# A change to a kernel

A Trainium2 kernel in raw Bass. Each change is traced through the code before it is run; then its result is given, and at the end why.

## The inputs

From the reference program:

~~~python
kernel_name = 'mk_hybrid_d1_jaxref_r8_8c681b'
~~~

The reference program's inputs, by name, type and shape:

~~~text
L0_attn_a_x: float32 [16, 256, 128]
L0_attn_a_gamma: float32 [1, 1, 128]
L0_attn_a_beta: float32 [1, 1, 128]
L0_attn_a_w_qkv: float32 [128, 384]
L0_attn_a_w_out: float32 [128, 128]
L0_attn_a_b_out: float32 [128]
L0_attn_b_w_qkv: float32 [384, 128]
L0_attn_b_b_qkv: float32 [384]
L0_attn_b_w_o: float32 [128, 128]
L0_attn_b_b_o: float32 [128]
L0_attn_b_w_iq: float32 [256, 128]
L0_attn_b_b_iq: float32 [256]
L0_attn_b_w_ik: float32 [64, 128]
L0_attn_b_b_ik: float32 [64]
L0_attn_b_w_iw: float32 [4, 128]
L0_attn_b_b_iw: float32 [4]
L0_ffn_Wr: float32 [128, 8]
L0_ffn_br: float32 [8]
L0_ffn_W1: float32 [8, 128, 512]
L0_ffn_b1: float32 [8, 512]
L0_ffn_W2: float32 [8, 512, 128]
L0_ffn_b2: float32 [8, 128]
~~~

## The kernel

This version passes the check below. Parts that the changes do not touch are left out, as marked.

~~~python
from contextlib import ExitStack
import numpy as np
import concourse.bass as bass
from concourse import mybir
F32 = mybir.dt.float32
BF16 = mybir.dt.bfloat16
I32 = mybir.dt.int32
U32 = mybir.dt.uint32
ALU = mybir.AluOpType
ACT = mybir.ActivationFunctionType
AX = mybir.AxisListType
P = 128
B, S, D = 16, 256, 128
C = S // P
T = B * C
TOKENS = B * S
HEADS, DIM_HEAD = 4, 32
IDX_HEADS, IDX_DIM, TOP_K = 4, 64, 32
E, F = 8, 512
FC = F // P
NT = T + E - 1
RAISED = {0: (1,), 1: (2, 3), 2: (4,), 3: (5,), 4: (6,), 5: (7,)}
SHIFTED = {0: (0,), 1: (1,), 2: (2, 3), 3: (4,), 4: (5,), 5: (6,), 6: (7,)}
TURN, HEAD = 8, 8
LIST, EXPERTS = 32, 20
TE_LEN = 48
EARLY = 24
EPS = 1e-5
ROW = 2 * D + 1
NEG = -3.0e38
KEEP_SLOTS, KEEP_ROUTE, KEEP_RANK, KEEP_GATHER, KEEP_STATS, KEEP_START = 22, 28, 8, 44, 14, 12
AHEAD, SLOW = (3, 8), 12
MAGIC = 1.5 * 2.0**30
W1_AT, B1_AT, B2_AT, W2_AT = 0, F, F + FC, F + FC + D
W1_LEN, W_LEN = W2_AT, W2_AT + F
CONSTS = [("ident", P), ("blocks", P), ("ones", P), ("below", P), ("cos", S), ("sin", S), ("jth", TE_LEN),
          ("down", E), ("keep", E * T), ("step", E), ("part", 1)]
FIRST = 3 * P
CONST_AT, CONST_LEN = {}, 0
for _name, _len in CONSTS:
    CONST_AT[_name] = (CONST_LEN, CONST_LEN + _len)
    CONST_LEN += _len
def constant_table():
    half = D // 2
    inv = (1.0 / 10000.0 ** (np.arange(half, dtype=np.float32) / np.float32(half))).astype(np.float32)
    ang = (np.arange(S, dtype=np.float32)[:, None] * inv[None, :]).astype(np.float32)
    cos, sin = np.cos(ang).T, np.sin(ang).T
    rows = np.arange(P)
    t = {
        "ident": np.eye(P),
        "blocks": rows[:, None] // DIM_HEAD == rows[None, :] // DIM_HEAD,
        "below": np.where(rows[:, None] < rows[None, :], 0.0, -1.0),
        "ones": np.ones((P, P)),
        "cos": np.concatenate([cos, cos]),
        "sin": np.concatenate([-sin, sin]),
        "jth": np.broadcast_to(np.arange(TE_LEN) * P, (P, TE_LEN)),
        "down": np.broadcast_to(E - np.arange(E), (P, E)),
        "keep": np.broadcast_to(np.arange(E * T) % T != 0, (P, E * T)),
        "step": np.broadcast_to(np.arange(E) * P, (P, E)),
        "part": rows[:, None],
    }
    return np.concatenate([np.asarray(t[n], np.float32).reshape(P, -1) for n, _ in CONSTS], axis=1)
class Step:
    def __init__(self, base, unroll=1, turn=0):
        self.base, self.unroll, self.turn = base, unroll, turn
    def item(self, lag):
        return self.base - lag + self.unroll * self.turn
    def slot(self, lag, ring):
        return (self.base - lag) % ring
    def lap(self, lag, ring):
        return (self.base - lag) // ring + self.unroll // ring * self.turn
    def on(self, lag, items):
        return not isinstance(self.turn, int) or 0 <= self.base - lag < items
def steps(eng, items, lag, head, unroll, ahead=0):
    turns = (items - ahead - head) // unroll
    for s in range(head):
        yield Step(s)
    with eng.Fori(0, turns) as turn:
        for k in range(unroll):
            yield Step(head + k, unroll, turn)
    for s in range(head + turns * unroll, items + lag):
        yield Step(s)
def after(eng, sem, count):
    if not isinstance(count, int) or count > 0:
        eng.wait_ge(sem, count)
def alone(eng, sem, count, passed):
    if isinstance(count, int):
        after(eng, sem, count)
    else:
        eng.wait_ge(sem, count)
        eng.sem_inc(passed, 1)
def build(nc, x, w_attn, w_idx, w_experts, b1_cols, b2, w_router, cols, b_out, b_o, b_iw, b_r, consts, out):
    with ExitStack() as ctx:
        def sb(name, shape, dt=F32):
            return ctx.enter_context(nc.sbuf_tensor(name, shape, dt))
        def sem(name):
            return ctx.enter_context(nc.semaphore(name))
        def sems(name, n):
            return [sem(f"{name}{i}") for i in range(n)]
        bank = [ctx.enter_context(nc.psum_tensor(f"bank{i}", [P, 512], F32)) for i in range(8)]
        rows_dram = [nc.dram_tensor(f"rows{i}", [TOKENS, ROW], F32, kind="Internal").ap() for i in range(2)]
        x2_dram = nc.dram_tensor("x2", [TOKENS, D], F32, kind="Internal").ap()
        X = sb("X", [P, T, D])
        cst = sb("cst", [P, CONST_LEN])
        WE = sb("WE", [P, E, W_LEN])
        WA = sb("WA", [P, 4 * D])
        WR = sb("WR", [P, E])
        COL = sb("COL", [P, 10])
        WB = sb("WB", [P, 10 * D])
        WVO = sb("WVO", [P, D])
        bout_bc = sb("bout_bc", [P, D])
        bo_bc = sb("bo_bc", [P, D])
        bv_bc = sb("bv_bc", [P, D])
        bv_rep = sb("bv_rep", [P, P])
        biw_bc = sb("biw_bc", [P, IDX_HEADS])
        br_bc = sb("br_bc", [P, E])
        zero = sb("zero", [P, 1])
        exp0 = sb("exp0", [P, 1])
        far = sb("far", [P, 1])
        mhalf = sb("mhalf", [P, 2, T // 4])
        eps = sb("eps", [P, 2 * C])
        xf = [sb(f"xf{i}", [P, C, D]) for i in range(2)]
        xfT = [sb(f"xfT{i}", [P, S]) for i in range(2)]
        stat3 = sb("stat3", [P, C, 6])
        mv3 = [sb(f"mv3_{i}", [P, C, 2]) for i in range(2)]
        vpe3 = sb("vpe3", [P, C])
        rs3 = [sb(f"rs3_{i}", [P, C]) for i in range(2)]
        logits = sb("logits", [P, T, E])
        def const(name):
            a, b = CONST_AT[name]
            return cst[:, a:b]
        ident, ones = const("ident"), const("ones")
        mv1 = sb("mv1", [P, T, 2])
        stat1 = sb("stat1", [P, T, 6])
        v1 = sb("v1", [P, 2, T])
        r1 = sb("r1", [P, 2, T])
        xs = sb("xs", [P, 2, T])
        xa = [sb(f"xa{i}", [P, C, D]) for i in range(2)]
        xaT = [sb(f"xaT{i}", [P, S]) for i in range(4)]
        kneg = [sb(f"kneg{i}", [P, 1]) for i in range(2)]
        ekT = [sb(f"ekT{i}", [P, S]) for i in range(2)]
# ... lines 142 to 158 left out
        pb = sb("pb", [P, E])
        slot_tab = sb("slot_tab", [P, P, T], BF16)
        tile_tab = sb("tile_tab", [P, T, T], BF16)
        col128 = sb("col128", [P, T], BF16)
        tile_of = sb("tile_of", [P, T], BF16)
        place = sb("place", [P, T], BF16)
        oneh_slot = sb("oneh_slot", [P, P, T], BF16)
        is_tile = sb("is_tile", [P, T, T], BF16)
        oneh_tile = sb("oneh_tile", [P, 2, T, T], BF16)
# ... lines 168 to 179 left out
        G_RING = 4
# ... lines 181 to 222 left out
        for n in "ab":
            tails.append({k: sem(f"{n}t_{k}") for k in
                          ("x", "st", "xf", "T", "xfT", "R", "lg") + (("mv", "ve", "rs") if n == "a" else ())} | {
                          "store": sems(f"{n}t_store", 2), "rest": sem(f"{n}t_rest")})
        rt = {k: sem(f"r_{k}") for k in ("v", "sub", "exp", "exp0", "gate", "rank", "tot", "tab", "tiles", "part", "col", "slots",
                                        "inv", "idx", "te", "mask")}
        ffns = [{k: sem(f"f{n}_{k}") for k in
# ... lines 230 to 235 left out
        def xrows(dram, b, lo, hi):
            return dram[bass.ds(b * S, S), lo:hi].rearrange("(c p) d -> p c d", p=P)
        def tiles(b):
            return bass.ds(b * C, C)
        def late(b):
            return bank[2] if isinstance(b, int) and b >= B - 3 and b % 2 else bank[6]
        def loaded(engine, table, at, count, top):
            _, values = nc.values_load_multi_w_load_instructions(
                table[0:1, bass.ds(at, count)], engines=(engine,), min_val=0, max_val=top,
                skip_runtime_bounds_check_because="they were clamped when they were written")
            return values
        def incidences(eng, lag):
            yield from (Step(s) for s in range(NT + lag))
        def opens(st, lag):
            return st.base <= T and ((st.base - HEAD) % TURN == 0 or st.base == lag or st.base == T)
        block = ctx.enter_context(nc.Block())
        @block.sync
        def _(sp):
# ... lines 254 to 272 left out
            def store_rows(n, st, lag, x_of):
                t, dram = tails[n], rows_dram[n]
                b, r = st.item(lag), st.slot(lag, 2)
                sp.wait_ge(t["xf"], b + 1)
                sp.dma_start(xrows(dram, b, 0, D), xf[r][:, :, :]).then_inc(t["store"][r], 16)
                sp.wait_ge(t["x"], b + 1)
                sp.dma_start(xrows(dram, b, D, 2 * D), x_of(b, r)).then_inc(t["store"][r], 16)
            def store_gates(n):
                for k, (lo, hi) in enumerate(((0, EARLY), (EARLY, T))):
                    sp.wait_ge(rt["gate"], 2 * n + k + 1)
                    sp.dma_start(rows_dram[n][lo * P:hi * P, 2 * D:ROW].rearrange("(c p) d -> p c d", p=P),
                                 gate[:, lo:hi].unsqueeze(2), allow_slow_non_contiguous=True).then_inc(tails[n]["rest"], 16)
            for st in steps(sp, B, 0, 4, 2):
                store_rows(0, st, 0, lambda b, r: X[:, tiles(b), :])
# ... lines 287 to 298 left out
        def _(pool):
# ... lines 300 to 302 left out
            pool.memset(mhalf[:, :, :], -0.5).then_inc(c_half, 1)
            pool.iota(slot_tab[:, :, :], [[-1, P], [0, T]], base=-1, channel_multiplier=0,
                      allow_small_or_imprecise_dtypes=True).then_inc(rt["tab"], 1)
            pool.iota(tile_tab[:, :, :], [[1, T], [0, T]], base=0, channel_multiplier=0,
# ... lines 307 to 311 left out
            def deviations(g, lo=0, hi=per):
                cs = slice(g * per + lo, g * per + hi)
                pool.wait_ge(a_var, g + 1)
                pool.tensor_tensor(r1[:, :, cs], v1[:, :, cs], mhalf[:, :, lo:hi], ALU.pow).then_inc(a_pow, 1)
            deviations(0, 0, C)
            deviations(0, C)
            def rstd(t, vpe, mv, rs, b, r):
                pool.wait_ge(t["mv"], b + 1)
                after(pool, t["rs"], b)
                pool.tensor_tensor(vpe[:, :], mv[r][:, :, 1], eps[:, 0:C], ALU.add).then_inc(t["ve"], 1)
                pool.wait_ge(t["ve"], b + 1)
                after(pool, t["xf"] if "xf" in t else t["xb"], b - 1)
                pool.tensor_tensor(rs[r][:, :], vpe[:, :], mhalf[:, 0, 0:C], ALU.pow).then_inc(t["rs"], 1)
            for st in steps(pool, B, 3, 7, 4, ahead=1):
                for g in RAISED.get(st.base, ()):
                    deviations(g)
                if st.on(1, B):
# ... lines 329 to 331 left out
                    pool.tensor_tensor(xres[r][:, :, :], xres[r][:, :, :],
                                       bout_bc[:, :].unsqueeze(1).to_broadcast([P, C, D]), ALU.add).then_inc(a_xres, 1)
                if st.on(3, B):
                    rstd(tails[0], vpe3, mv3, rs3, st.item(3), st.slot(3, 2))
# ... lines 336 to 357 left out
            def gather_x(b):
                r = b % 2
                after(pool, b_["x"][r], 16 * C * (b // 2))
                for c in range(C):
                    t = b * C + c
                    pool.indirect_dma_start(X[:, t, :], None, x2_dram,
                                            bass.IndirectOffsetOnAxis(ap=pidx[:, t:t + 1], axis=0)
                                            ).then_inc(b_["x"][r], 16)
            def inverse_std(u):
                r = u % 2
                lo, hi = (0 if u + 2 < B else C), (2 * C if u >= 2 else C)
                pool.wait_ge(b_["mv"], u + 3)
                after(pool, b_["xb"], min(u + 1, B))
                after(pool, tails[1]["xf"], u - 3)
                pool.tensor_tensor(vpe2[r][:, lo:hi], mv2[r][:, lo:hi, 1], eps[:, lo:hi], ALU.add).then_inc(b_["ve"], 1)
                pool.wait_ge(b_["ve"], u + 3)
                pool.tensor_tensor(rs2[r][:, lo:hi], vpe2[r][:, lo:hi], mhalf[:, 0, lo:hi], ALU.pow).then_inc(b_["rs"], 1)
            def add_heads(b, r, c):
                pool.wait_ge(b_["prt"], C * b + c + 1)
                after(pool, b_["s1"], C * (b - 1))
                pool.tensor_tensor(head_sum[r][:, c, :], part[r][:, c, 0, :], part[r][:, c, 1, :],
                                   ALU.add).then_inc(b_["hs"], 1)
# ... lines 380 to 387 left out
            for s in range(B + 2):
                b, r = s, s % 2
                if b < B:
                    after(pool, tails[1]["xf"], b - 2)
                    pool.wait_ge(b_["pje"], 8 * b + 7)
                    pool.tensor_tensor(qk[r][:, 0:2, :], qk[r][:, 0:2, :], const("cos").unsqueeze(1).to_broadcast([P, 2, S]),
                                       ALU.mult).then_inc(b_["rp"], 1)
                    pool.tensor_tensor(qk[r][:, 2:4, :], qk[r][:, 2:4, :], const("sin").unsqueeze(1).to_broadcast([P, 2, S]),
                                       ALU.mult).then_inc(b_["rp"], 1)
                    add_heads(b, r, 0)
                    pool.wait_ge(b_["rp"], 2 * (b + 1))
                    after(pool, b_["S"], C * (b - 1))
                    pool.tensor_tensor(qr[r][:, :, :], qk[r][:, 0:2, :], qk[r][:, 2:4, :], ALU.add).then_inc(b_["qr"], 1)
                    add_heads(b, r, 1)
                inverse_std(s)
                if b + 3 < B:
                    gather_x(b + 3)
                if b < B:
                    after(pool, tails[1]["xf"], b - 1)
                    pool.wait_ge(b_["xb"], b + 1)
                    pool.tensor_tensor(X[:, b * C:(b + 1) * C, :], X[:, b * C:(b + 1) * C, :],
                                       bo_bc[:, :].unsqueeze(1).to_broadcast([P, C, D]), ALU.add).then_inc(b_["xo"], 1)
            experts_pool(1)
        @block.tensor
        def _(pe):
            def router(n, b, r, where, spare=0):
                t = tails[n]
                pe.wait_ge(t["xfT"], b + 1)
                after(pe, t["lg"], b - spare)
                for c in range(C):
                    mm = pe.matmul(where[:, c * E:(c + 1) * E], xfT[r][:, c * P:(c + 1) * P], WR[:, :], start=True, stop=True)
                mm.then_inc(t["R"], 1)
            def keep_clock(count, where):
                for i in range(count):
                    pe.transpose(where, ident, ident)
            def turn_xf(n, b, r, where, spare=0):
                t = tails[n]
                pe.wait_ge(t["xf"], b + 1)
                after(pe, t["xfT"], b - spare)
                after(pe, t["lg"], b - spare)
                for c in range(C):
                    mm = pe.transpose(where[:, c * P:(c + 1) * P], xf[r][:, c, :], ident)
                mm.then_inc(t["T"], 1)
            pe.wait_ge(ld_c, 48)
            keep_clock(KEEP_START, bank[7][:, 0:P])
            for st in steps(pe, B, 6, 7, 4, ahead=1):
                b, r = st.item(0), st.slot(0, 2)
                if st.on(0, B):
                    pe.wait_ge(a_xa, b + 1)
                    after(pe, a_xaT, b)
                    for c in range(C):
                        mm = pe.transpose(bank[2][:, c * P:(c + 1) * P], xa[r][:, c, :], ident)
                    mm.then_inc(a_T, 1)
                if st.on(1, B):
                    p, q = st.item(1), st.slot(1, 2)
                    pe.wait_ge(a_exp, p + 1)
                    after(pe, a_ek, p)
                    for c in range(C):
                        mm = pe.transpose(bank[5][:, c * P:(c + 1) * P], ekT[q][:, c * P:(c + 1) * P], ident)
                    mm.then_inc(a_ekT, 1)
                if st.on(2, B):
                    p, q = st.item(2), st.slot(2, 2)
                    pe.wait_ge(a_cm, p + 1)
                    pe.matmul(bank[3][:, D:2 * D], cm[q][:, :], WA[:, 3 * D:4 * D], start=True, stop=True).then_inc(a_G, 1)
                if st.base == 6:
                    pe.wait_ge(ld_w, 64)
                if st.base >= B + 2:
                    if st.on(5, B):
                        keep_clock(3, bank[1][:, 0:P])
                        turn_xf(0, st.item(5), st.slot(5, 2), late(st.item(5)), 1)
                if st.on(6, B):
                    router(0, st.item(6), st.slot(6, 2), late(st.item(6))[:, S:S + C * E],
                           int(st.base >= B + 4))
                if st.on(0, B):
                    k = st.slot(0, 4)
                    pe.wait_ge(a_xaT, b + 1)
                    after(pe, a_exp, b)
                    pe.matmul(bank[0][:, 0:S], WA[:, D:2 * D], xaT[k][:, :], start=True, stop=True).then_inc(a_K, 1)
                    after(pe, a_va, b)
                    for c in range(C):
                        mm = pe.matmul(bank[1][:, c * D:(c + 1) * D], xaT[k][:, c * P:(c + 1) * P],
                                       WA[:, 2 * D:3 * D], start=True, stop=True)
                    mm.then_inc(a_V, 1)
                if st.on(2, B):
                    p, q = st.item(2), st.slot(2, 2)
                    pe.wait_ge(a_Gs, p + 1)
                    after(pe, a_Hs, p)
                    pe.matmul(bank[7][:, 0:D], WA[:, 0:D], Gs[q][:, :], start=True, stop=True).then_inc(a_H, 1)
                if st.on(5, B) and st.base < B + 2:
                    turn_xf(0, st.item(5), st.slot(5, 2), bank[6])
                if st.on(1, B):
                    p, q = st.item(1), st.slot(1, 2)
                    pe.wait_ge(a_ek, p + 1)
                    pe.wait_ge(a_va, p + 1)
                    after(pe, a_Gs, p)
                    for c in range(C):
                        mm = pe.matmul(bank[3][:, 0:D], va[q][:, c, :], ek[q][:, c, :], start=(c == 0), stop=(c == C - 1))
                    mm.then_inc(a_ctx, 1)
                if st.on(2, B):
                    p, q = st.item(2), st.slot(2, 2)
                    pe.wait_ge(a_Hs, p + 1)
                    after(pe, tails[0]["x"], p)
                    for c in range(C):
                        mm = pe.matmul(bank[4][:, c * D:(c + 1) * D], xaT[st.slot(2, 4)][:, c * P:(c + 1) * P], Hs[q][:, :],
                                       start=True, stop=True)
                    mm.then_inc(a_out, 1)
            def route_tensor(n):
                keep_clock(KEEP_RANK, bank[1][:, 0:P])
                pe.wait_ge(rt["rank"], n + 1)
                pe.matmul(bank[0][:, 0:E], const("below"), incl[:, :, T - 1], start=True, stop=True)
                pe.matmul(bank[0][:, E:2 * E], ones, incl[:, :, T - 1], start=True, stop=True).then_inc(rt["tot"], 1)
                if n == 0:
                    pe.wait_ge(ld_wb, 48)
                    pe.wait_ge(b_["row"], 1)
                    pe.matmul(bank[3][:, 0:D], bv_rep[:, :], WB[:, 7 * D:8 * D], start=True, stop=True)
                    pe.matmul(bank[4][:, 0:D], WB[:, 8 * D:9 * D], WB[:, 7 * D:8 * D], start=True, stop=True).then_inc(b_["wvo"], 1)
                keep_clock(KEEP_SLOTS, bank[2][:, 0:P])
                pe.wait_ge(rt["part"], n + 1)
                pe.wait_ge(rt["col"], n + 1)
                for c in range(T):
                    if c % (T // 2) == 0:
                        pe.wait_ge(rt["slots"], 2 * n + c // (T // 2) + 1)
                    mm = pe.matmul(bank[1][:, 0:2 * T].rearrange("p (a j) -> p a j", a=2), oneh_slot[:, :, c],
                                   oneh_tile[:, :, :, c], start=(c == 0), stop=(c == T - 1))
                mm.then_inc(rt["inv"], 1)
                keep_clock(KEEP_ROUTE, bank[2][:, 0:P])
            def experts_tensor(n):
                f = ffns[n]
                pe.wait_ge(rt["te"], n + 1)
                for s in range(NT + 2):
                    st = Step(s)
                    if s == 0:
                        tile = loaded(mybir.EngineType.PE, ti, 0, LIST, T - 1)
                        expert = loaded(mybir.EngineType.PE, te, 0, EXPERTS, E - 1)
                    if s - 1 == LIST:
                        tile = loaded(mybir.EngineType.PE, ti, LIST, NT - LIST, T - 1)
                    if s - 2 == EXPERTS:
                        expert = loaded(mybir.EngineType.PE, te, EXPERTS, NT - EXPERTS, E - 1)
                    if st.on(0, T):
                        j, r = st.item(0), st.slot(0, 2)
                        g = st.slot(0, G_RING)
                        pe.wait_ge(f["g"][g], 16 * (st.lap(0, G_RING) + 1))
                        after(pe, f["xgT"], j - 1)
                        pe.transpose(bank[6 + r][:, 0:P], xg[:, j, 0:D], ident).then_inc(f["T"], 1)
                    if st.on(1, NT):
                        j, r = st.item(1), st.slot(1, 2)
                        pe.wait_ge(f["xgT"], min(j + 1, T))
                        pe.wait_ge(f["w1"], j + 1)
                        after(pe, f["hA"], 2 * (j - 1))
                        after(pe, f["hV"], 2 * (j - 1))
                        moving = xgT[:, bass.ds(tile[(s - 1) % LIST], 1), :].rearrange("p a d -> p (a d)")
                        for k in range(FC):
                            mm = pe.matmul(bank[r + 2 * (k // 2)][:, k % 2 * P:(k % 2 + 1) * P],
                                           w1[st.slot(1, 4)][:, k * P:(k + 1) * P], moving, start=True, stop=True)
                            if k % 2:
                                mm.then_inc(f["H"], 1)
                    if st.on(2, NT):
                        j, r = st.item(2), st.slot(2, 2)
                        pe.wait_ge(f["hA"], 2 * (j + 1))
                        pe.wait_ge(f["hV"], 2 * (j + 1))
                        after(pe, f["yb"], j - 1)
                        for k in range(FC):
                            mm = pe.matmul(bank[4 + r][:, 0:D], hT[r][:, k, :],
                                           WE[:, bass.ds(expert[(s - 2) % EXPERTS], 1), W2_AT + k * D:W2_AT + (k + 1) * D
                                              ].rearrange("p a d -> p (a d)"), start=(k == 0), stop=(k == FC - 1))
                        mm.then_inc(f["Y"], 1)
            route_tensor(0)
            experts_tensor(0)
            pe.wait_ge(ffns[0]["y"], NT)
            pe.wait_ge(b_["vo"], 2)
            keep_clock(KEEP_GATHER, bank[4][:, 0:P])
            pe.wait_ge(b_["x"][0], 16 * C)
            keep_clock(KEEP_STATS, bank[4][:, 0:P])
            def turn_rows(b, r):
                pe.wait_ge(b_["xb"], b + 1)
                for c in range(C):
                    mm = pe.transpose(bank[4][:, c * P:(c + 1) * P], xb[r][:, c, :], ident)
                mm.then_inc(b_["T"], 1)
            turn_rows(0, 0)
            for st in (Step(s) for s in range(B + 4)):
                def project(pair):
                    b, r = st.item(0), st.slot(0, 2)
                    after(pe, b_["pje"], 8 * b + 2 * (pair - 1))
                    for i in (2 * pair, 2 * pair + 1):
                        to = bank[2 + pair % 2][:, i % 2 * S:(i % 2 + 1) * S]
                        if i < 7:
                            mm = pe.matmul(to, WB[:, i * D:(i + 1) * D], xbT[r][:, :], start=True, stop=True)
                        else:
                            for c in range(C):
                                mm = pe.matmul(to[:, c * D:(c + 1) * D], xbT[r][:, c * P:(c + 1) * P], WVO[:, :],
                                               start=True, stop=True)
                    mm.then_inc(b_["pj"], 1)
                def turn_probabilities(b, r, c):
                    pe.wait_ge(b_["exp"], C * b + c + 1)
                    for k in range(C):
                        mm = pe.transpose(bank[4][:, c * S + k * P:c * S + (k + 1) * P], pr[r][:, c, k * P:(k + 1) * P], ident)
                    return mm
                def index_scores(c):
                    b, r = st.item(0), st.slot(0, 2)
                    for h in range(IDX_HEADS):
                        lo = IDX_DIM * (h % 2)
                        if h < 2:
                            after(pe, b_["rel"], 2 * (C * b + c - 1) + h + 1)
                        mm = pe.matmul(bank[h % 2][:, h // 2 * S:(h // 2 + 1) * S],
                                       iq[r][lo:lo + IDX_DIM, h // 2, c * P:(c + 1) * P], ik[r][lo:lo + IDX_DIM, :],
                                       start=True, stop=True)
                        if h >= 2:
                            mm.then_inc(b_["idx"], 1)
                if st.on(4, B):
                    after(pe, tails[1]["x"], min(st.item(3) + 1, B) if st.base >= B else st.item(3) + 1)
                    router(1, st.item(4), st.slot(4, 2), bank[7][:, S:S + C * E])
                if st.on(0, B):
                    pe.wait_ge(b_["xbT"], st.item(0) + 1)
                    project(0)
                    project(1)
                    project(2)
                if st.base == B + 1:
                    keep_clock(10, bank[2][:, 0:P])
                if st.on(2, B):
                    b, r = st.item(2), st.slot(2, 2)
                    after(pe, b_["prT"], b)
                if st.on(0, B):
                    project(3)
                if st.on(2, B):
                    turn_probabilities(b, r, 0)
                    turn_probabilities(b, r, 1).then_inc(b_["PT"], 1)
                if st.on(0, B):
                    b, r = st.item(0), st.slot(0, 2)
                    after(pe, tails[1]["xfT"], b - 3)
                    for c in range(C):
                        mm = pe.matmul(bank[5][:, S + c * IDX_HEADS:S + (c + 1) * IDX_HEADS], xbT[r][:, c * P:(c + 1) * P],
                                       WB[:, 9 * D:9 * D + IDX_HEADS], start=True, stop=True)
# ... lines 620 to 653 left out
            def xf_out(n, b, r, where):
                t = tails[n]
                act.wait_ge(t["T"], b + 1)
                after(act, t["R"], b - 1)
                act.activation(xfT[r][:, :], where, ACT.Copy).then_inc(t["xfT"], 1)
            def logits_out(n, b, where):
                t = tails[n]
                act.wait_ge(t["R"], b + 1)
                act.activation(logits[:, tiles(b), :], where.rearrange("p (c e) -> p c e", c=C), ACT.Copy).then_inc(t["lg"], 1)
            def route_exp(n, k):
                lo, hi = ((0, EARLY), (EARLY, T))[k]
                act.wait_ge(rt["sub"], 2 * n + k + 1)
                act.activation(r_b[:, lo:hi, :], r_a[:, lo:hi, :], ACT.Exp).then_inc(rt["exp"], 1)
# ... lines 667 to 716 left out
            def route_scalar(n):
                if n == 0:
                    act.wait_ge(b_["wvo"], 1)
                    act.activation(bv_bc[:, :], bank[3][:, 0:D], ACT.Copy).then_inc(b_["row"], 1)
                    act.activation(WVO[:, :], bank[4][:, 0:D], ACT.Copy).then_inc(b_["vo"], 1)
                act.wait_ge(rt["tiles"], n + 1)
                act.activation(oneh_tile[:, 0, :, :], is_tile[:, :, :], ACT.Copy, scale=const("part")).then_inc(rt["part"], 1)
# ... lines 724 to 729 left out
                def copy_weights(j):
                    if j % LIST == 0:
                        expert[:] = loaded(mybir.EngineType.Activation, te, j, min(LIST, NT - j), E - 1)
                    after(act, f["y"], j - 3)
                    act.activation(w1[j % 4][:, :], WE[:, bass.ds(expert[j % LIST], 1), 0:W1_LEN
                                                       ].rearrange("p a w -> p (a w)"), ACT.Copy).then_inc(f["w1"], 1)
# ... lines 736 to 758 left out
            def normalise_b(st, lag):
                b, r = st.item(lag), st.slot(lag, 2)
                act.wait_ge(b_["nb"], b + 1)
                after(act, b_["T"], b - 1)
                for c in range(C):
                    at = bass.ds(b * C + c, 1)
                    ins = act.activation(xb[r][:, c, :], X[:, at, :].rearrange("p a d -> p (a d)"), ACT.Identity,
                                         scale=rs2[r][:, c:c + 1], bias=nb[r][:, c:c + 1])
                ins.then_inc(b_["xb"], 1)
            def turned(b, r):
                act.wait_ge(b_["T"], b + 1)
                after(act, b_["idx"], 2 * C * (b - 1))
                act.activation(xbT[r][:, :], bank[4][:, 0:S], ACT.Copy).then_inc(b_["xbT"], 1)
# ... lines 772 to 775 left out
                def projected(pair, which=(0, 1)):
                    act.wait_ge(b_["pj"], 5 * b + pair + 1)
                    for i in (2 * pair + w for w in which):
                        src = bank[2 + pair % 2][:, i % 2 * S:(i % 2 + 1) * S]
                        if i == 3:
                            after(act, b_["qr"], b - 1)
                        if i < 7:
                            dst = iq[r][:, i, :] if i < 2 else ik[r][:, :] if i == 2 else qk[r][:, (0, 2, 1, 3)[i - 3], :]
                            act.activation(dst, src, ACT.Identity, bias=COL[:, 2 + i:3 + i]).then_inc(b_["pje"], 1)
                        else:
                            after(act, b_["PV"], C * (b - 2))
                            act.activation(vb[st.slot(0, 3)][:, :, :], src.rearrange("p (c d) -> p c d", c=C), ACT.Copy).then_inc(b_["pje"], 1)
# ... lines 788 to 843 left out
        def _(dve):
            def stats(t, x_of, stat, mv, b, r, free, count):
                spread(t, x_of, stat)
                aggregate(t, stat, mv, b, r, free, count)
            def spread(t, x_of, stat):
                for c in range(C):
                    ins = dve.bn_stats(stat[:, c, :], x_of(c))
                ins.then_inc(t["st"], 1)
            def aggregate(t, stat, mv, b, r, free, count):
                alone(dve, t["st"], b + 1, passed["dve"])
                alone(dve, free, count, passed["dve"])
                for c in range(C):
                    ins = dve.bn_aggr(mv[r][:, c, :], stat[:, c, :])
                ins.then_inc(t["mv"], 1)
            def normalise(t, key, x_of, dst, mv, rs, b, r):
                dve.wait_ge(t["rs"], b + 1)
                dve.wait_ge(t["mv"], b + 1)
                for c in range(C):
                    ins = dve.tensor_scalar(dst[:, c, :], x_of(c), mv[r][:, c, 0:1], rs[r][:, c:c + 1],
                                            ALU.subtract, ALU.mult)
                ins.then_inc(t[key], 1)
            def one_tile(b, c):
                return X[:, bass.ds(b * C + c, 1), :].rearrange("p a d -> p (a d)")
            per = T // 8
            def coefficients(g):
                cs = slice(g * per, (g + 1) * per)
                dve.wait_ge(a_pow, g + 2)
                dve.tensor_scalar(xs[:, 0, cs], r1[:, 0, cs], 1.0, None, ALU.add)
                dve.scalar_tensor_tensor(xs[:, 1, cs], mv1[:, cs, 0], -1.0, r1[:, 0, cs], ALU.mult, ALU.mult).then_inc(a_coef, 1)
            def variances(g):
                cs = slice(g * per, (g + 1) * per)
                dve.wait_ge(ld_x[g // 2], 16)
                for c in range(g * per, (g + 1) * per):
# ... lines 877 to 882 left out
                dve.wait_ge(a_stat, 2 * g + 2)
                dve.tensor_scalar(v1[:, 0, cs], mv1[:, cs, 1], EPS, None, ALU.add)
                dve.tensor_scalar(v1[:, 1, cs], mv1[:, cs, 1], 1.0 + EPS, EPS * EPS, ALU.mult, ALU.add).then_inc(a_var, 1)
            def twice_normal(b, r):
                after(dve, a_T, b - 1)
                for c in range(C):
                    at = bass.ds(b * C + c, 1)
                    ins = dve.tensor_scalar(xa[r][:, c, :], one_tile(b, c), mv1[:, at, 0], r1[:, 1, at],
                                            ALU.subtract, ALU.mult)
                ins.then_inc(a_xa, 1)
            links = [0]
            def link(ins):
                links[0] += 1
                ins.then_inc(rt["v"], 1)
                dve.wait_ge(rt["v"], links[0])
            v = lambda k: r_m[:, k, :]
            def route_differences(n, k):
                lo, hi = ((0, EARLY), (EARLY, T))[k]
                every = lambda a: a[:, lo:hi].unsqueeze(2).to_broadcast([P, hi - lo, E])
                dve.wait_ge(tails[n]["lg"], hi // C)
                link(dve.tensor_tensor(r_a[:, lo:hi, :], logits[:, lo:hi, :],
                                       br_bc[:, :].unsqueeze(1).to_broadcast([P, hi - lo, E]), ALU.add))
                link(dve.tensor_reduce(v(0)[:, lo:hi], r_a[:, lo:hi, :], AX.X, ALU.max))
                dve.tensor_tensor(r_a[:, lo:hi, :], r_a[:, lo:hi, :], every(v(0)), ALU.subtract).then_inc(rt["sub"], 1)
            def route_choices(n, k):
                lo, hi = ((0, EARLY), (EARLY, T))[k]
                every = lambda a: a[:, lo:hi].unsqueeze(2).to_broadcast([P, hi - lo, E])
                dve.wait_ge(rt["exp"], 2 * n + k + 1)
                link(dve.scalar_tensor_tensor(r_c[:, lo:hi, :], r_b[:, lo:hi, :], exp0[:, :],
                                              const("down").unsqueeze(1).to_broadcast([P, hi - lo, E]), ALU.is_equal, ALU.mult))
                link(dve.tensor_reduce(v(1)[:, lo:hi], r_c[:, lo:hi, :], AX.X, ALU.max))
                link(dve.tensor_tensor(oh[:, :, lo:hi].rearrange("p e t -> p t e"), r_c[:, lo:hi, :], every(v(1)), ALU.is_equal))
            def route_gates(n, k):
                lo, hi = ((0, EARLY), (EARLY, T))[k]
                link(dve.tensor_reduce(v(2)[:, lo:hi], r_b[:, lo:hi, :], AX.X, ALU.add))
                after(dve, tails[0]["rest"], 32 * n)
                dve.reciprocal(gate[:, lo:hi], v(2)[:, lo:hi]).then_inc(rt["gate"], 1)
            variances(0)
            dve.wait_ge(a_pow, 1)
            twice_normal(0, 0)
            dve.wait_ge(ld_c, 48)
            for st in steps(dve, B, 4, 7, 4, ahead=1):
                b, r = st.item(0), st.slot(0, 2)
                if st.base == 0:
                    variances(1)
                for g in SHIFTED.get(st.base, ()):
                    coefficients(g)
                if st.on(2, B):
                    p, q = st.item(2), st.slot(2, 2)
                    dve.wait_ge(a_exp, p + 1)
                    after(dve, a_Gs, p - 1)
                    dve.reciprocal(einv[q][:, :], esum[st.slot(2, 4)][:, :]).then_inc(a_einv, 1)
                if st.on(3, B):
                    n, m = st.item(3), st.slot(3, 2)
                    alone(dve, tails[0]["x"], n + 1, passed["dve"])
                    alone(dve, tails[0]["mv"], n, passed["dve"])
                    spread(tails[0], lambda c: one_tile(n, c), stat3)
                if st.on(2, B):
                    dve.wait_ge(a_G, p + 1)
                    dve.wait_ge(a_einv, p + 1)
                    after(dve, a_H, p - 1)
                    dve.tensor_scalar(Gs[q][:, :], bank[3][:, D:2 * D], einv[q][:, :], float(DIM_HEAD) ** -0.5,
                                      ALU.mult, ALU.mult).then_inc(a_Gs, 1)
                if st.on(3, B):
                    aggregate(tails[0], stat3, mv3, n, m, tails[0]["xf"], n - 1)
                if st.on(0, B):
                    dve.wait_ge(a_K, b + 1)
                    after(dve, a_exp, b - 1)
                    dve.tensor_reduce(kneg[r][:, :], bank[0][:, 0:S], AX.X, ALU.max, negate=True).then_inc(a_kneg, 1)
                if st.on(-1, B):
                    twice_normal(st.item(-1), st.slot(-1, 2))
                if st.base == 0:
                    variances(2)
                    variances(3)
                if st.on(4, B):
                    n, m = st.item(4), st.slot(4, 2)
                    after(dve, tails[0]["store"][m], 32 * st.lap(4, 2))
                    after(dve, tails[0]["T"], n - 1)
                    normalise(tails[0], "xf", lambda c: one_tile(n, c), xf[m], mv3, rs3, n, m)
                if st.on(1, B):
                    p, q = st.item(1), st.slot(1, 2)
                    dve.wait_ge(a_ctx, p + 1)
                    after(dve, a_G, p - 1)
                    dve.tensor_tensor(cm[q][:, :], bank[3][:, 0:D], const("blocks"), ALU.mult).then_inc(a_cm, 1)
                if st.base == 1:
                    variances(4)
                if st.base == B + 1:
                    dve.wait_ge(ld_wb, 48)
                    dve.wait_ge(rt["exp0"], 1)
                    route_differences(0, 0)
                if st.on(2, B):
                    p, q = st.item(2), st.slot(2, 2)
                    dve.wait_ge(a_out, p + 1)
                    dve.wait_ge(a_xres, p + 1)
                    dve.tensor_tensor(X[:, tiles(p), :], bank[4][:, 0:S].rearrange("p (c d) -> p c d", c=C),
                                      xres[q][:, :, :], ALU.add).then_inc(tails[0]["x"], 1)
                if st.base in (2, 3, 4):
                    variances(st.base + 3)
            def route_vector(n):
                route_differences(n, 1)
                route_choices(n, 1)
                dve.tensor_tensor_scan(incl[:, :, :].rearrange("p e t -> p (e t)"), const("keep"),
                                       oh[:, :, :].rearrange("p e t -> p (e t)"), 0.0, ALU.mult, ALU.add).then_inc(rt["rank"], 1)
                route_gates(n, 1)
                over_t = lambda a: a.unsqueeze(2).to_broadcast([P, E, T])
                dve.wait_ge(rt["tot"], n + 1)
                link(dve.tensor_tensor_scan(cum[:, :], ones[:, 0:E], bank[0][:, E:2 * E], 0.0, ALU.mult, ALU.add))
                link(dve.tensor_tensor(pb[:, :], cum[:, :], bank[0][:, 0:E], ALU.add))
                link(dve.tensor_tensor(rr[:, :, :], incl[:, :, :], over_t(pb[:, :]), ALU.add))
                link(dve.tensor_tensor(rr[:, :, :], rr[:, :, :], oh[:, :, :], ALU.mult))
                link(dve.tensor_reduce(v(3), rr[:, :, :].rearrange("p e t -> p t e"), AX.X, ALU.add))
                link(dve.tensor_scalar(v(4), v(3), -(P / 2 + 0.5), MAGIC, ALU.add, ALU.add))
                link(dve.tensor_scalar(tile_of[:, :], v(4), MAGIC, 1.0 / P, ALU.subtract, ALU.mult))
                if n == 0:
                    dve.wait_ge(rt["tab"], 4)
                dve.tensor_tensor(is_tile[:, :, :], tile_tab[:, :, :], tile_of[:, :].unsqueeze(1).to_broadcast([P, T, T]),
                                  ALU.is_equal).then_inc(rt["tiles"], 1)
                link(dve.scalar_tensor_tensor(place[:, :], v(4), MAGIC, v(3), ALU.subtract, ALU.subtract))
                dve.wait_ge(rt["tiles"], n + 1)
                dve.tensor_tensor(oneh_tile[:, 1, :, :], is_tile[:, :, :], col128[:, :].unsqueeze(1).to_broadcast([P, T, T]),
                                  ALU.mult).then_inc(rt["col"], 1)
                for g in range(2):
                    cs = slice(g * T // 2, (g + 1) * T // 2)
                    dve.tensor_tensor(oneh_slot[:, :, cs], slot_tab[:, :, cs], place[:, cs].unsqueeze(1).to_broadcast([P, P, T // 2]),
                                      ALU.is_equal).then_inc(rt["slots"], 1)
                first = lambda a: a.unsqueeze(1).to_broadcast([P, TE_LEN, E - 1])
                last = lambda a: a.unsqueeze(2).to_broadcast([P, TE_LEN, E - 1])
                link(dve.tensor_scalar(edge[:, :], cum[:, :], -(P / 2 - 0.5), MAGIC, ALU.add, ALU.add))
                link(dve.tensor_scalar(edge[:, :], edge[:, :], MAGIC - P, float(TOKENS), ALU.subtract, ALU.min))
                link(dve.tensor_tensor(edge[:, :], edge[:, :], const("step"), ALU.add))
                link(dve.tensor_tensor(after_e[:, :, :], last(const("jth")), first(edge[:, 0:E - 1]), ALU.is_ge))
                link(dve.tensor_reduce(te_f[:, :], after_e[:, :, :], AX.X, ALU.add))
                link(dve.scalar_tensor_tensor(ti_f[:, :], const("jth"), 1.0 / P, te_f[:, :], ALU.mult, ALU.subtract))
                dve.tensor_copy(te[:, :], te_f[0:1, :])
                dve.tensor_scalar(ti[:, :], ti_f[0:1, :], float(T - 1), None, ALU.min).then_inc(rt["te"], 1)
                dve.wait_ge(rt["inv"], n + 1)
                link(dve.tensor_reduce(idxf[:, :], bank[1][:, 0:2 * T].rearrange("p (a j) -> p j a", a=2), AX.X, ALU.add))
                dve.tensor_copy(gidx[:, :], idxf[:, :]).then_inc(rt["idx"], 1)
                link(dve.tensor_scalar(slot_f[:, :], ti_f[:, :], float(P), const("part"), ALU.mult, ALU.add))
                link(dve.tensor_tensor(after_e[:, :, :], last(slot_f[:, :]), first(cum[:, 0:E - 1]), ALU.is_ge))
                link(dve.tensor_reduce(es_f[:, :], after_e[:, :, :], AX.X, ALU.add))
                dve.tensor_tensor(mine[:, :], es_f[:, :], te_f[:, :], ALU.is_equal).then_inc(rt["mask"], 1)
                if n == 0:
                    dve.tensor_scalar(pidx[:, :], v(3), -1.0, None, ALU.add).then_inc(rt["mask"], 1)
            def experts_vector(n):
                f = ffns[n]
                dve.wait_ge(rt["mask"], 2 * n + (2 if n == 0 else 1))
                dve.wait_ge(rt["te"], n + 1)
                tile = loaded(mybir.EngineType.DVE, ti, 0, LIST, T - 1)
                for st in incidences(dve, 2):
                    s = st.base
                    if s - 2 == LIST:
                        tile = loaded(mybir.EngineType.DVE, ti, s - 2, min(LIST, NT - (s - 2)), T - 1)
                    if st.on(2, NT):
                        j, r = st.item(2), st.slot(2, 2)
                        at = bass.ds(tile[(s - 2) % LIST], 1)
                        dve.wait_ge(f["H"], 2 * (j + 1))
                        after(dve, f["y"], j - 1)
                        dve.tensor_tensor(gm[r][:, :], xg[:, at, 2 * D:ROW].rearrange("p a d -> p (a d)"),
                                          mine[:, bass.ds(j, 1)], ALU.mult).then_inc(f["gm"], 1)
                    if st.on(1, NT):
                        j, r = st.item(1), st.slot(1, 2)
                        dve.wait_ge(f["w1"], j + 1)
                        dve.wait_ge(f["H"], 2 * (j + 1))
                        after(dve, f["Y"], j - 1)
                        for k in range(FC // 2, FC):
                            dve.tensor_scalar(hT[r][:, k, :], bank[2 + r][:, k % 2 * P:(k % 2 + 1) * P],
                                              w1[st.slot(1, 4)][:, B1_AT + k:B1_AT + k + 1], 0.0,
                                              ALU.add, ALU.max).then_inc(f["hV"], 1)
                    if st.on(2, NT):
                        j, r = st.item(2), st.slot(2, 2)
                        dve.wait_ge(f["Y"], j + 1)
                        dve.tensor_tensor(yb[r][:, :], bank[4 + r][:, 0:D], w1[st.slot(2, 4)][:, B2_AT:B2_AT + D],
                                          ALU.add).then_inc(f["yb"], 1)
                        dve.wait_ge(f["gm"], j + 1)
                        dve.wait_ge(f["yb"], j + 1)
                        after(dve, f["y"], j)
                        acc = xg[:, at, D:2 * D].rearrange("p a d -> p (a d)")
                        dve.scalar_tensor_tensor(acc, yb[r][:, :], gm[r][:, :], acc, ALU.mult, ALU.add).then_inc(f["y"], 1)
            route_choices(0, 0)
            route_gates(0, 0)
            route_vector(0)
            experts_vector(0)
            scale = float(D) ** -0.5
            def spread_x2(st):
                b, r = st.item(-2), st.slot(-2, 2)
                alone(dve, b_["x"][r], 16 * C * (st.lap(-2, 2) + 1), passed["dve"])
                alone(dve, b_["mv"], b, passed["dve"])
                for c in range(C):
                    dve.bn_stats(stat2[:, c, :], one_tile(b, c)).then_inc(b_["st"], 1)
            def spread_x3(st):
                b = st.item(2)
                alone(dve, tails[1]["x"], b + 1, passed["dve"])
                for c in range(C):
                    dve.bn_stats(stat2[:, C + c, :], one_tile(b, c)).then_inc(tails[1]["st"], 1)
            def aggregate_both(st):
                u, r = st.item(0), st.slot(0, 2)
                after(dve, tails[1]["xf"], u - 3)
                if st.on(-2, B):
                    alone(dve, b_["st"], C * (u + 3), passed["dve"])
                if st.on(2, B):
                    alone(dve, tails[1]["st"], C * (u - 1), passed["dve"])
                for c in range(2 * C):
                    if st.on(-2, B) if c < C else st.on(2, B):
                        ins = dve.bn_aggr(mv2[r][:, c, :], stat2[:, c, :])
                ins.then_inc(b_["mv"], 1)
            def shifts(st, lag):
                b, r = st.item(lag), st.slot(lag, 2)
                dve.wait_ge(b_["rs"], b + 1)
                after(dve, b_["xb"], b - 1)
                dve.scalar_tensor_tensor(nb[r][:, :], mv2[r][:, 0:C, 0], -1.0, rs2[r][:, 0:C],
                                         ALU.mult, ALU.mult).then_inc(b_["nb"], 1)
            def index_weights(b, r):
                dve.wait_ge(b_["pj"], 5 * (b + 1))
                dve.tensor_tensor(iw[r][:, :, :], bank[5][:, S:S + C * IDX_HEADS].rearrange("p (c h) -> p c h", c=C),
                                  biw_bc[:, :].unsqueeze(1).to_broadcast([P, C, IDX_HEADS]), ALU.add).then_inc(b_["iwe"], 1)
            def attended(st):
                b, r = st.item(2), st.slot(2, 2)
                dve.wait_ge(b_["exp"], C * (b + 1))
                after(dve, tails[1]["x"], b)
                dve.reciprocal(pinv[:, :], psm[r][:, :]).then_inc(b_["pinv"], 1)
                dve.wait_ge(b_["pinv"], b + 1)
                dve.wait_ge(b_["PV"], C * (b + 1))
                dve.wait_ge(b_["xo"], b + 1)
                for c in range(C):
                    ins = dve.scalar_tensor_tensor(one_tile(b, c), bank[7][:, c * D:(c + 1) * D], pinv[:, c:c + 1],
                                                   one_tile(b, c), ALU.mult, ALU.add)
                ins.then_inc(tails[1]["x"], 1)
            def xf_b(st):
                b, r = st.item(3), st.slot(3, 2)
                after(dve, tails[1]["T"], b - 1)
                after(dve, tails[1]["store"][r], 32 * st.lap(3, 2))
                dve.wait_ge(b_["rs"], b + 5)
                u = (st.base - 1) % 2
                for c in range(C):
                    ins = dve.tensor_scalar(xf[r][:, c, :], one_tile(b, c), mv2[u][:, C + c, 0:1], rs2[u][:, C + c:C + c + 1],
                                            ALU.subtract, ALU.mult)
                ins.then_inc(tails[1]["xf"], 1)
# ... lines 1121 to 1126 left out
                def add_third(b, r, c):
                    dve.wait_ge(b_["hs"], C * b + c + 1)
                    dve.scalar_tensor_tensor(wk[r][:, c, :], rel[r][:, c, 2, :], iw[r][:, c, 2:3], head_sum[r][:, c, :],
                                             ALU.mult, ALU.add).then_inc(b_["s1"], 1)
                def add_fourth(c):
                    dve.wait_ge(b_["s1"], C * b + c + 1)
                    dve.scalar_tensor_tensor(wk[r][:, c, :], rel[r][:, c, 3, :], iw[r][:, c, 3:4], wk[r][:, c, :],
                                             ALU.mult, ALU.add).then_inc(b_["wk"], 1)
                def mask_logits(c):
                    alone(dve, b_["pen"], C * p + c + 1, passed["dve"])
                    alone(dve, b_["S"], C * (p + 1), passed["dve"])
                    alone(dve, b_["PT"], p - 1, passed["dve"])
                    dve.tensor_tensor_reduce(lg[q][:, c, :], bank[6][:, c * S:(c + 1) * S], pen[:, c, :], -scale, 3.0e38,
                                             ALU.add, ALU.min, lmin[q][:, c:c + 1]).then_inc(b_["ttr"], 1)
# ... lines 1141 to 1187 left out
def kernel(**inputs):
# ... lines 1189 to 1191 left out
    def row(v):
        return np.ascontiguousarray(v).reshape(1, -1)
# ... lines 1194 to 1225 left out
    aps = {k: nc.dram_tensor(k, v.shape, mybir.dt.from_np(v.dtype), kind="ExternalInput").ap() for k, v in arrays.items()}
    out = nc.dram_tensor("out", (TOKENS, D), F32, kind="ExternalOutput").ap()
# ... lines 1228 to 1231 left out
~~~

## The check

Each version is built for the chip and then run in the instruction-level simulator with its race detector on. The run must end, and the outputs must be finite and agree with the reference within bounds. A version can fail by a data race, a semaphore race, a deadlock, NaN or inf, wrong values, a read of memory that it has not written, or a refusal by the build. The simulator fills memory that was never written with NaN and refuses most reads of bytes that still belong to an earlier tile. The race detector takes semaphore waits and drains, with what follows from them, as order. Queue order serves between TensorE's matmuls and transposes, except in the row-tile case below; on another engine it does not order a compute instruction's write after an earlier compute instruction's read, whatever the distance. It also counts as data races, when nothing orders them, two engines on one PSUM bank and 32-partition quadrant, reads included; two matmuls from different row tiles of one tiling mode into one bank and quadrant; and two Pool instructions in which different Q7 cores both read or both write the same 16 partitions, the cores being counted from each operand's start partition. A wait on an engine's compute instruction covers its earlier compute instructions. Most reads of SBUF or PSUM bytes last written under another tensor's name are refused, padding included.

## Change 1, to the kernel above

~~~diff
--- before.py
+++ after.py
@@ -506,7 +506,7 @@
                 pe.wait_ge(rt["col"], n + 1)
                 for c in range(T):
                     if c % (T // 2) == 0:
-                        pe.wait_ge(rt["slots"], 2 * n + c // (T // 2) + 1)
+                        pe.wait_ge(rt["slots"], 4 * n + c // (T // 4) + 1)
                     mm = pe.matmul(bank[1][:, 0:2 * T].rearrange("p (a j) -> p a j", a=2), oneh_slot[:, :, c],
                                    oneh_tile[:, :, :, c], start=(c == 0), stop=(c == T - 1))
                 mm.then_inc(rt["inv"], 1)
@@ -1001,9 +1001,9 @@
                 dve.wait_ge(rt["tiles"], n + 1)
                 dve.tensor_tensor(oneh_tile[:, 1, :, :], is_tile[:, :, :], col128[:, :].unsqueeze(1).to_broadcast([P, T, T]),
                                   ALU.mult).then_inc(rt["col"], 1)
-                for g in range(2):
-                    cs = slice(g * T // 2, (g + 1) * T // 2)
-                    dve.tensor_tensor(oneh_slot[:, :, cs], slot_tab[:, :, cs], place[:, cs].unsqueeze(1).to_broadcast([P, P, T // 2]),
+                for g in range(4):
+                    cs = slice(g * T // 4, (g + 1) * T // 4)
+                    dve.tensor_tensor(oneh_slot[:, :, cs], slot_tab[:, :, cs], place[:, cs].unsqueeze(1).to_broadcast([P, P, T // 4]),
                                       ALU.is_equal).then_inc(rt["slots"], 1)
                 first = lambda a: a.unsqueeze(1).to_broadcast([P, TE_LEN, E - 1])
                 last = lambda a: a.unsqueeze(2).to_broadcast([P, TE_LEN, E - 1])
~~~

### Trace

1. The diff, in order.
   - Hunk 1, `route_tensor`: the wait on `rt["slots"]` changes from `2 * n + c // (T // 2) + 1` to `4 * n + c // (T // 4) + 1`. The guard `if c % (T // 2) == 0` stays. It touches the reads of `oneh_slot[:, :, c]` and the matmuls into `bank[1][:, 0:2 * T]`.
   - Hunk 2, `route_vector`: the loop that writes `oneh_slot` goes from 2 pieces to 4, each of T // 4 columns, each incrementing `rt["slots"]` by 1.

2. Constants: B = 16, C = 256 // 128 = 2, T = 32. So T // 2 = 16 and T // 4 = 8. The slices `slice(g * T // 4, (g + 1) * T // 4)` give 0:8, 8:16, 16:24, 24:32. All 32 columns are covered once. The operands are `oneh_slot[:, :, cs]` [128, 128, 8], `slot_tab[:, :, cs]` [128, 128, 8], and `place[:, cs]` broadcast to [P, P, 8]. The shapes agree, and all three are BF16 in SBUF from the same declarations as before. The instruction form is unchanged.

3. Producer counts. For n = 0, `rt["slots"]` goes 1, 2, 3, 4 after g = 0, 1, 2, 3. For n = 1 it goes 5, 6, 7, 8. Value 4n + g + 1 means that columns up to 8(g + 1) are written.

4. Consumer trips. The guard is true at c = 0 and c = 16 only.
   - c = 0, n = 0: 0 // 8 + 1 = 1, so the wait is for 1.
   - c = 16, n = 0: 16 // 8 + 1 = 3, so the wait is for 3.
   - n = 1: the waits are for 5 and 7.
   
   All are reachable, with no count above 4 or 8, so no wait here stands for ever.

5. Which columns does each wait cover? Wait 1 covers columns 0 to 7. The matmuls at c = 0..7 read those. At c = 8 the guard `c % 16 == 0` is false, and no wait is issued before `oneh_slot[:, :, 8]` is read. That column is written by g = 1, whose increment takes the count to 2. The next wait, at c = 16, comes after the reads of 8..15. Wait 3 covers 16..23. At c = 24 again there is no wait, although g = 3 writes 24..31 and takes the count to 4.

6. Could another wait on the tensor queue order g = 1 before c = 8? Before the loop stand `rt["rank"]`, `ld_wb`, `b_["row"]`, `rt["part"]` and `rt["col"]`. `rt["col"]` is incremented by the `oneh_tile[:, 1]` multiply, which precedes the slot loop on the vector queue, so it covers nothing of `oneh_slot`. `rt["part"]` comes from the scalar engine after `rt["tiles"]`, earlier still. `rt["rank"]` is earlier too. Inside the loop the only wait is the one edited. Nothing orders the write of columns 8..15 before the reads at c = 8..15, nor 24..31 before c = 24..31.

7. How large is the window? One piece has 128 × 8 = 1024 elements per partition. The Trainium skill's VectorE page gives `tensor_tensor` at best 2 elements per cycle at 0.96 GHz, so at least 512 cycles, about 0.53 µs, plus a fixed cost. The eight matmuls at c = 0..7 have N = 64 output columns, which that skill's TensorE page puts near 25 to 60 ns each. They can finish in about half the time of a piece, so c = 8 may truly read column 8 while it is being written. The `place` broadcast has a zero innermost step along neither P nor cs issue here, so the rate is not faster than this.

8. What would the stale data be for n = 0? `oneh_slot` has no earlier writer in the printed lines, so a read ahead of g = 1 could find unwritten bytes. For n = 1 the bytes hold the first layer's one-hot. Either is a consequence of the same missing order; the detector judges the unordered pair itself.

9. Reverse direction, n = 1 writes against n = 0 reads. The vector queue waits `rt["inv"]` >= 1 in `route_vector(0)` before continuing, and that increment is on the last matmul, c = 31. The n = 1 writes follow. This is ordered as before.

10. Other users of `rt["slots"]`: none in the printed lines. The waits on `rt["v"]` on the vector queue go through `link`, which counts only linked instructions; the slot pieces are not linked, so its counts are unchanged. `place` is written by a linked instruction, so all four pieces read it settled.

11. Weighing. Shapes, slices and totals are sound, and no deadlock appears. The fault is certain on every schedule as an unordered pair: the vector writes of `oneh_slot` columns 8..15 against the tensor reads at c = 8..15, with 24..31 alike. The forecast is a data race, with a read of unwritten bytes as a less likely first symptom in the first layer.

Verdict before the run: it fails with a data race (chance of passing: 3 in 100).

### Result

The version failed with a data race.

~~~text
RaceCondition: Single-core race (core 0)
READ(oneh_slot) without proper synchronization with prior op WRITE(oneh_slot) which is DVE instruction #333, but this READ is only synchronized with DVE instructions through #332.
Prior Instruction I-10975 : DVE TensorTensor out=[dt.bfloat16@oneh_slot_set+8:[[4096, 128], [32, 128], [1, 8]]] in=[dt.bfloat16@slot_tab_set+8:[[4096, 128], [32, 128], [1, 8]], dt.bfloat16@place_set+8:[[32, 128], [0, 128], [1, 8]]] op=AluOpType.is_equal  update:S[r_slots]++1
Current Instruction I-2027 :  PE Matmult out=[dt.float32@bank1_set:[[512, 128], [1, 64]]] in=[dt.bfloat16@oneh_tile_set+8:[[2048, 128], [32, 64]], dt.bfloat16@oneh_slot_set+8:[[4096, 128], [32, 128]]] start_tensor_calc=False stop_tensor_calc=False tile_size=(128, 128) tile_position=(0, 0) 
~~~

## Trying a fix

Step 5 found it. The message's read at `oneh_slot_set+8` is the matmul at c = 8; DVE instruction #333 is piece g = 1, writing columns 8..15, while the wait for 1 reaches only #332, piece g = 0. The guard must fire every T // 4 columns, which also covers 24..31.

~~~diff
--- before.py
+++ after.py
@@ -506,5 +506,5 @@
                 pe.wait_ge(rt["col"], n + 1)
                 for c in range(T):
-                    if c % (T // 2) == 0:
+                    if c % (T // 4) == 0:
                         pe.wait_ge(rt["slots"], 4 * n + c // (T // 4) + 1)
                     mm = pe.matmul(bank[1][:, 0:2 * T].rearrange("p (a j) -> p a j", a=2), oneh_slot[:, :, c],
~~~

The guard now fires at c = 0, 8, 16 and 24, waiting for 1, 2, 3, 4 in the first layer and 5, 6, 7, 8 in the second, exactly the values the four pieces give. Each column read follows its write. The two added waits sit on counts the vector queue reaches without needing these matmuls, since `rt["inv"]` is awaited only later. A second fault hidden behind the first looks unlikely. Chance of passing: 96 in 100.

The patched version passed the check.

The run confirms that the guard at `c % (T // 4) == 0` closes both gaps, 8..15 and 24..31; the patched version was not run on a chip. The patch cures the fault and keeps the four pieces and their wait targets. Each wait asks only for the piece about to be read, so no overlap that the change could rightly have is given up. The try's "must fire every T // 4 columns" is too strict: with the guard left at `T // 2`, waits for 2 and 4 in the first layer and 6 and 8 in the second would also order every read, but would hold the first read of each half for two pieces.

## Why change 1 failed

The deciding rule, from the Trainium skill's overview, is that engines run in parallel and synchronize only through semaphores. Before the change the vector loop wrote two pieces of T // 2 columns and the guard fired every T // 2 columns, so each piece had its own wait before its first read. A chip has nothing else ordering the pair, so stale or unwritten columns could enter the sum (not run).

The trace in hindsight. Steps 4 to 6 decided it. Step 7 is loose: "about half the time of a piece" is only one point in the range that its figures give, 200 to 480 ns for eight matmuls against 533 ns plus a fixed cost, and it leaves out the weight loads; at the skill's 81 ns per pair for N = 128, eight take about 648 ns. Its last sentence is garbled: the message shows `place` with step 0 over the 128 slots and unit step over the 8 innermost columns, and no bound on the rate follows from that. So how often a chip would lose is open, while the missing order is not. Step 8's doubt about unwritten bytes first is settled: the race was reported. Its "no earlier writer" rests on printed lines only. The gap at columns 24..31, in steps 5, 6 and 11, was not named by the message; the patched version has it closed.

To carry over. When a producer loop is split into more pieces, check the consumer's guard as well as its wait target: before the first read of a piece's columns there must be a wait that covers that piece's write. One wait for a later count may cover several pieces, but a count that reaches only the first of them leaves the others unordered.
